# A change to a kernel

A Trainium2 kernel in Tile for eight cores. Each change is traced through the code before it is run; then its result is given, and at the end why.

## The inputs

From the reference program:

~~~python
kernel_name = 'mk_sandwich_d1_jaxref_r8_65a3ac'
~~~

The reference program's inputs, by name, type and shape, before any split over the cores:

~~~text
L0_attn_x: bfloat16 [8, 512, 128]
L0_attn_Wq: bfloat16 [128, 128]
L0_attn_bq: bfloat16 [128]
L0_attn_Wk: bfloat16 [128, 128]
L0_attn_bk: bfloat16 [128]
L0_attn_Wv: bfloat16 [128, 128]
L0_attn_bv: bfloat16 [128]
L0_attn_Wo: bfloat16 [128, 128]
L0_attn_bo: bfloat16 [128]
L0_attn_attn_scale: bfloat16 [1]
L0_ffn_gate_w: bfloat16 [16, 128]
L0_ffn_gate_b: bfloat16 [16]
L0_ffn_We1: bfloat16 [16, 128, 64]
L0_ffn_be1: bfloat16 [16, 64]
L0_ffn_We2: bfloat16 [16, 64, 128]
L0_ffn_be2: bfloat16 [16, 128]
L0_ffn_We3: bfloat16 [16, 128, 64]
L0_ffn_be3: bfloat16 [16, 64]
L0_ffn_ws1: bfloat16 [128, 128]
L0_ffn_bs1: bfloat16 [128]
L0_ffn_ws2: bfloat16 [128, 128]
L0_ffn_bs2: bfloat16 [128]
L0_ffn_ws3: bfloat16 [128, 128]
L0_ffn_bs3: bfloat16 [128]
~~~

## The kernel

This version passes the check below. Lines that stand in the diff are not repeated here, as marked.

~~~python
from concourse import mybir, bass
from concourse.masks import make_identity
F32 = mybir.dt.float32
BF16 = mybir.dt.bfloat16
ALU = mybir.AluOpType
ACT = mybir.ActivationFunctionType
# ... lines 7 to 12 stand in the diff
    nc = tc.nc
    I = {k.replace("L0_", ""): v for k, v in ins.items()}
    out = outs[0]
    V, S, G, T = nc.vector, nc.scalar, nc.gpsimd, nc.tensor
    with tc.sbuf_pool(name="const", bufs=1) as cp, tc.sbuf_pool(name="pt", bufs=6) as ptp, tc.sbuf_pool(
        name="ffn", bufs=5
    ) as fp, tc.sbuf_pool(name="small", bufs=2) as sp, tc.psum_pool(name="ps_s", bufs=2) as pss, tc.psum_pool(
        name="ps_o", bufs=1
    ) as pso, tc.psum_pool(name="ps_m", bufs=3) as psm:
        def s_tile():
            return pss.tile([P, 2, 512], F32, name="s_p")
        def m_tile(shape, dt, name):
# ... lines 25 to 94 stand in the diff
        qT = cp.tile([P, 512], BF16, name="qT")
        kb = cp.tile([P, 512], BF16, name="kb")
        kz = cp.tile([P, 16, 512], BF16, name="kz")
# ... lines 98 to 104 stand in the diff
            st = sp.tile([P, n, 6], F32, name=f"st_{tag}{n}")
            mv = sp.tile([P, n, 2], F32, name=f"mv_{tag}{n}")
            for i in range(n):
                V.bn_stats(out=st[:, i, :], in_=src(i))
            for i in range(n):
                V.bn_aggr(out=mv[:, i, :], in_=st[:, i, :])
            return mv
        def rstd(mv, n, tag):
            rs = sp.tile([P, n], F32, name=f"rs_{tag}{n}")
            V.tensor_scalar(out=rs[:], in0=mv[:, :, 1], scalar1=EPS, scalar2=None, op0=ALU.add)
            G.tensor_tensor(out=rs[:], in0=rs[:], in1=mhalf[:, 0:n], op=ALU.pow)
            return rs
        def ts_norm(eng, o, i, mv, rs, t):
            eng.tensor_scalar(out=o, in0=i, scalar1=mv[:, t, 0:1], scalar2=rs[:, t : t + 1], op0=ALU.subtract, op1=ALU.mult)
        def prologue():
            mv = sp.tile([P, 4, 2], F32, name="mv_a")
            st = sp.tile([P, 4, 6], F32, name="st_a")
            rs = sp.tile([P, 4], F32, name="rs_a")
            xTv = lambda w: xT[:, 2 * w : 2 * w + 2, :].rearrange("p t q -> p (t q)")
            wT_p = m_tile([P, 2, P], BF16, "wT_p")
            for i in range(2):
                T.transpose(out=wT_p[:, i, :], in_=wraw[:, i, :], identity=ident[:])
            S.copy(out=wT[:, 0:2, :], in_=wT_p[:])
            c_p = m_tile([P, 1], BF16, "c_p")
            T.transpose(out=c_p[:], in_=rows[:, 0:P], identity=ident[0:1, 0:1])
            for w in (1, 0):
                for t in (2 * w, 2 * w + 1):
                    V.bn_stats(out=st[:, t, :], in_=x[:, t, :])
                for t in (2 * w, 2 * w + 1):
                    V.bn_aggr(out=mv[:, t, :], in_=st[:, t, :])
                sl = slice(2 * w, 2 * w + 2)
                V.tensor_scalar(out=rs[:, sl], in0=mv[:, sl, 1], scalar1=EPS, scalar2=None, op0=ALU.add)
                G.tensor_tensor(out=rs[:, sl], in0=rs[:, sl], in1=mhalf[:, 0:2], op=ALU.pow)
            V.tensor_copy(bqc[:], c_p[:])
            V.tensor_copy(scf[:], scb[:])
            V.tensor_scalar(out=bqs[:], in0=bqc[:], scalar1=scf[:], scalar2=None, op0=ALU.mult)
            for w in (1, 0):
                for t in (2 * w, 2 * w + 1):
                    ts_norm(V, xn[:, t, :], x[:, t, :], mv, rs, t)
                xT_p = m_tile([P, 2, P], BF16, "xT_p")
                for t in (2 * w, 2 * w + 1):
                    T.transpose(out=xT_p[:, t - 2 * w, :], in_=xn[:, t, :], identity=ident[:])
                if w == 1:
                    V.tensor_copy(xT[:, 2:4, :], xT_p[:])
                    k_p = m_tile([P, 256], F32, "k_p")
                    T.matmul(out=k_p[:], lhsT=wT[:, 0, :], rhs=xTv(1), start=True, stop=True)
                    V.tensor_copy(kb[:, 256:512], k_p[:])
                    q_p = m_tile([P, 256], F32, "q_p")
                    T.matmul(out=q_p[:], lhsT=wT[:, 1, :], rhs=xTv(1), start=True, stop=True)
                    S.activation(out=qT[:, 256:512], in_=q_p[:], func=ACT.Identity, scale=scf[:], bias=bqs[:])
                else:
                    S.copy(out=xT[:, 0:2, :], in_=xT_p[:])
            wv_p = m_tile([P, P], BF16, "wv_p")
            T.transpose(out=wv_p[:], in_=wraw[:, 2, :], identity=ident[:])
            S.copy(out=wT[:, 2, :], in_=wv_p[:])
            k_p = m_tile([P, 256], F32, "k_p")
            T.matmul(out=k_p[:], lhsT=wT[:, 0, :], rhs=xTv(0), start=True, stop=True)
            S.copy(out=kb[:, 0:256], in_=k_p[:])
# ... lines 163 to 170 stand in the diff
        def values(w):
            v_p = m_tile([P, 2, P], F32, "v_p")
            for i in range(2):
# ... lines 174 to 181 stand in the diff
            ts = []
            for kt in kts:
                nq = len([q for q in qts if q <= kt])
                hpb = 512 // (nq * P)
                for h0 in range(0, 16, 2 * hpb):
                    t = Tile_()
                    t.qts, t.q0, t.kt, t.nq, t.w, t.hpb, t.h0 = qts, qts[0], kt, nq, nq * P, hpb, h0
                    t.diag, t.pool, t.lag = kt in qts, pool_mask, lag
                    t.first, t.last = not ts, False
                    t.stop = kt == kts[-1]
                    ts.append(t)
            ts[-1].last = True
            return ts
        def scores(t):
            s_p = s_tile()
            for hh in range(2 * t.hpb):
                T.matmul(
                    out=s_p[:, hh // t.hpb, (hh % t.hpb) * t.w : (hh % t.hpb + 1) * t.w],
                    lhsT=kz[:, t.h0 + hh, t.kt * P : (t.kt + 1) * P],
                    rhs=qT[:, t.q0 * P : t.q0 * P + t.w],
                    start=True,
                    stop=True,
                )
            t.pt = ptp.tile([P, 2, 512], BF16, name="pt")
            S.activation(out=t.pt[:], in_=s_p[:], func=ACT.Exp)
        def mask(t):
            if not t.diag:
                return
            n = 2 * t.hpb
# ... lines 211 to 220 stand in the diff
        def av(t):
            if t.first:
                o_now[0] = pso.tile([P, len(t.qts), 16, 9], F32, name="o_p")
            o_p = o_now[0]
            start = t.first
            for hh in range(2 * t.hpb):
                for q in range(t.nq):
                    c = (hh % t.hpb) * t.w + q * P
                    T.matmul(
                        out=o_p[:, q, t.h0 + hh, :],
                        lhsT=t.pt[:, hh // t.hpb, c : c + P],
                        rhs=va[:, t.kt, t.h0 + hh, :],
                        start=start,
                        stop=t.stop,
                        skip_group_check=True,
                    )
                    start = False
            return o_p if t.last else None
        x1 = cp.tile([P, 4, P], F32, name="x1")
        ytile = cp.tile([P, 4, P], BF16, name="ytile")
        def post(qts, o_p, tail):
            n = len(qts)
            q0 = qts[0]
            ntok = n * P
            tw = slice(q0, q0 + n)
            rec = sp.tile([P, n, 16], F32, name=f"rec{n}")
            V.reciprocal(out=rec[:], in_=o_p[:, :, :, 8])
            att = sp.tile([P, n, P], BF16, name=f"att{n}")
            for i in range(n):
                V.tensor_tensor(
                    out=att[:, i, :].rearrange("p (h d) -> p h d", d=8),
                    in0=o_p[:, i, :, 0:8],
                    in1=rec[:, i, :].unsqueeze(2).to_broadcast([P, 16, 8]),
                    op=ALU.mult,
                )
            yield
            aT_p = m_tile([P, n, P], BF16, "aT_p")
            for i in range(n):
                T.transpose(out=aT_p[:, i, :], in_=att[:, i, :], identity=ident[:])
            aT = sp.tile([P, n, P], BF16, name=f"aT{n}")
            V.tensor_copy(aT[:], aT_p[:])
# ... lines 262 to 269 stand in the diff
            x1s = sp.tile([P, n, P], F32, name=f"x1s{n}")
            for i, t in enumerate(qts):
                V.scalar_tensor_tensor(out=x1s[:, i, :], in0=y_p[:, i, :], scalar=rs[:, i : i + 1], in1=x[:, t, :], op0=ALU.mult, op1=ALU.add)
            mrs = sp.tile([P, n], F32, name=f"mrs{n}")
            G.tensor_tensor(out=mrs[:], in0=mv[:, :, 0], in1=rs[:], op=ALU.mult)
            mv = stats(lambda i: x1s[:, i, :], qts, "c")
            rs = rstd(mv, n, "c")
            yield
            xn2 = sp.tile([P, n, P], BF16, name=f"xn2{n}")
            for i, t in enumerate(qts):
                ts_norm(V, xn2[:, i, :], x1s[:, i, :], mv, rs, i)
                G.tensor_scalar(out=x1[:, t, :], in0=x1s[:, i, :], scalar1=mrs[:, i : i + 1], scalar2=None, op0=ALU.subtract)
            yield
            x2_p = m_tile([P, n, P], BF16, "x2_p")
# ... lines 284 to 290 stand in the diff
            for i in range(n):
                T.matmul(out=l_p[:, i, :], lhsT=x2T[:, i, :], rhs=gwT[:], start=True, stop=True)
            nmx = sp.tile([P, n], F32, name=f"nmx{n}")
            V.tensor_reduce(out=nmx[:], in_=l_p[:], axis=AX.X, op=ALU.max, negate=True)
            ex = sp.tile([P, n, 16], F32, name=f"ex{n}")
            sm = sp.tile([P, n], F32, name=f"sm{n}")
# ... lines 297 to 352 stand in the diff
                V.scalar_tensor_tensor(out=sc[:, i, :], in0=gbb[:], scalar=sm[:, i : i + 1], in1=ex[:, i, :], op0=ALU.mult, op1=ALU.add)
            s4 = sc[:].rearrange("p n (g u v) -> p (n g) u v", u=2, v=2)
            hi = sp.tile([P, 4 * n, 2], F32, name=f"hi{n}")
            V.tensor_tensor(out=hi[:], in0=s4[:, :, :, 0], in1=s4[:, :, :, 1], op=ALU.max)
            su = sp.tile([P, 4 * n, 2], F32, name=f"su{n}")
            V.tensor_tensor(out=su[:], in0=s4[:, :, :, 0], in1=s4[:, :, :, 1], op=ALU.add)
            gsum = sp.tile([P, 4 * n], F32, name=f"gsum{n}")
            V.tensor_tensor(out=gsum[:], in0=hi[:, :, 0], in1=hi[:, :, 1], op=ALU.add)
            su1 = sp.tile([P, 4 * n], F32, name=f"su1{n}")
            V.tensor_tensor(out=su1[:], in0=su[:, :, 0], in1=su[:, :, 1], op=ALU.max)
            V.tensor_tensor(out=gsum[:], in0=gsum[:], in1=su1[:], op=ALU.max)
            cmp = sp.tile([P, n, 4, 4], F32, name=f"cmp{n}")
            for i in range(n):
                gi = gsum[:, 4 * i : 4 * i + 4]
                V.tensor_tensor(
                    out=cmp[:, i], in0=gi.unsqueeze(1).to_broadcast([P, 4, 4]), in1=gi.unsqueeze(2).to_broadcast([P, 4, 4]), op=ALU.is_gt
                )
            rank = sp.tile([P, 4 * n], F32, name=f"rank{n}")
            V.reduce_sum(out=rank[:], in_=cmp[:].rearrange("p n a b -> p (n a) b"), axis=AX.X)
# ... lines 372 to 378 stand in the diff
            m8 = sp.tile([P, n, 8], F32, name=f"m8{n}")
            for i in range(n):
                V.max(out=m8[:, i, :], in_=sc[:, i, :])
                G.tensor_scalar(out=ex[:, i, :], in0=ex[:, i, :], scalar1=rsm[:, i : i + 1], scalar2=None, op0=ALU.mult)
# ... lines 383 to 409 stand in the diff
            rs = rstd(mv, n, "d")
            yield
            zt = sp.tile([P, n, P], F32, name=f"zt{n}")
# ... lines 413 to 458 stand in the diff
                if i < 3:
                    kz_late(4 * i + 4)
# ... lines 461 to 492 stand in the diff
~~~

## The check

Each version is built for the chip and then run in the instruction-level simulator with its race detector on. The run must end, and the outputs must be finite and agree with the reference within bounds. A version can fail by a data race, a semaphore race, a deadlock, NaN or inf, wrong values, a read of memory that it has not written, or a refusal by the build. The simulator fills memory that was never written with NaN and refuses most reads of bytes that still belong to an earlier tile. Tile gives a tile its slot at its first write; tiles of one tag take their slots in the order in which the code first writes them, while other ready work may be reordered; a deadlock over slots is found when the kernel is built.

## Change 1, to the kernel above

~~~diff
--- before.py
+++ after.py
@@ -7,6 +7,8 @@
 AX = mybir.AxisListType
 P = 128
 EPS = 1e-5
+SHIFT = 0.25
+PLAN = {8: [(0, 1)], 9: [(0, 1)], 10: [(0, 1)], 11: [(0, 1)], 12: [(0, 1)], 14: [(0, 1)], 15: [(0, 1), (1, 1)], 16: [(0, 1), (1, 1)], 17: [(0, 1), (1, 1)], 18: [(0, 1), (1, 1)], 19: [(0, 1), (1, 1)]}
 def input_shard_spec():
     return {"L0_attn_x": (("core_a", "core_b", "hbm"), None, None)}
 def kernel(tc, ins, outs):
@@ -25,70 +27,74 @@
             return psm.tile(shape, dt, name=name, tag="m")
         S.preload_act_table_set("exp_and_others")
         x = cp.tile([P, 4, P], BF16, name="x")
-        xsrc = I["attn_x"][0].rearrange("(t p) c -> p t c", p=P)
-        nc.sync.dma_start(out=x[:, 2:4, :], in_=xsrc[:, 2:4, :])
+        xsrc = I["attn_x"][0].rearrange("(t h p) c -> h p t c", h=2, p=64)
         wraw = cp.tile([P, 4, P], BF16, name="wraw")
-        for i, n in enumerate(["Wk", "Wq"]):
-            S.dma_start(out=wraw[:, i, :], in_=I["attn_" + n][:, :])
-        nc.sync.dma_start(out=x[:, 0:2, :], in_=xsrc[:, 0:2, :])
-        brow = cp.tile([1, P], BF16, name="brow")
-        bo_row = cp.tile([1, P], BF16, name="bo_row")
+        nc.sync.dma_start(out=x[0:64, 2:4, :], in_=xsrc[1, :, 2:4, :])
+        S.dma_start(out=x[64:128, 2:4, :], in_=xsrc[0, :, 2:4, :])
+        nc.sync.dma_start(out=wraw[:, 0, :], in_=I["attn_Wk"][:, :])
+        S.dma_start(out=wraw[:, 1, :], in_=I["attn_Wq"][:, :])
+        nc.sync.dma_start(out=x[0:64, 0:2, :], in_=xsrc[1, :, 0:2, :])
+        nc.sync.dma_start(out=x[64:128, 0:2, :], in_=xsrc[0, :, 0:2, :])
         rows = cp.tile([1, 2 * P], BF16, name="rows")
         nc.sync.dma_start(out=rows[:, 0:P], in_=I["attn_bq"][:].unsqueeze(0))
         scb = cp.tile([P, 1], BF16, name="scb")
         nc.sync.dma_start(out=scb[:], in_=I["attn_attn_scale"][:].partition_broadcast(P))
         nc.sync.dma_start(out=wraw[:, 2, :], in_=I["attn_Wv"][:, :])
-        bvc = cp.tile([P, 1], BF16, name="bvc")
         nc.sync.dma_start(out=rows[:, P : 2 * P], in_=I["attn_bv"][:].unsqueeze(0))
         nc.sync.dma_start(out=wraw[:, 3, :], in_=I["attn_Wo"][:, :])
+        brow = cp.tile([1, P], BF16, name="brow")
         nc.sync.dma_start(out=brow[:], in_=I["attn_bo"][:].unsqueeze(0))
         gw = cp.tile([16, P], BF16, name="gw")
         nc.sync.dma_start(out=gw[:], in_=I["ffn_gate_w"][:, :])
-        we1 = cp.tile([P, 16, 64], BF16, name="we1")
-        we3 = cp.tile([P, 16, 64], BF16, name="we3")
-        we2 = cp.tile([P, 8, P], BF16, name="we2")
-        nc.sync.dma_start(out=we1[:], in_=I["ffn_We1"][:, :, :].rearrange("e c i -> c e i"))
-        bf = cp.tile([P, P], BF16, name="bf")
-        G.memset(bf[:], 0.0)
-        nc.sync.dma_start(out=bf[0:8, :], in_=I["ffn_be1"][:, :].rearrange("(m e) i -> m (e i)", e=2))
-        nc.sync.dma_start(out=bf[8:16, :], in_=I["ffn_be3"][:, :].rearrange("(m e) i -> m (e i)", e=2))
-        nc.sync.dma_start(out=bf[16:17, :], in_=I["ffn_bs1"][:].unsqueeze(0))
-        nc.sync.dma_start(out=bf[17:18, :], in_=I["ffn_bs3"][:].unsqueeze(0))
+        we = cp.tile([P, 2304], BF16, name="we")
+        brows = cp.tile([1, 2304], BF16, name="brows")
+        wecol = lambda a, b: we[:, a:b].rearrange("c (e i) -> c e i", i=64)
+        nc.sync.dma_start(out=wecol(0, 1024), in_=I["ffn_We1"][:, :, :].rearrange("e c i -> c e i"))
+        nc.sync.dma_start(out=brows[:, 0:1024], in_=I["ffn_be1"][:, :].rearrange("e i -> (e i)").unsqueeze(0))
+        nc.sync.dma_start(out=wecol(1024, 2048), in_=I["ffn_We3"][:, :, :].rearrange("e c i -> c e i"))
+        nc.sync.dma_start(out=brows[:, 1024:2048], in_=I["ffn_be3"][:, :].rearrange("e i -> (e i)").unsqueeze(0))
+        nc.sync.dma_start(out=we[:, 2048:2176], in_=I["ffn_ws1"][:, :])
+        nc.sync.dma_start(out=we[:, 2176:2304], in_=I["ffn_ws3"][:, :])
+        nc.sync.dma_start(out=brows[:, 2048:2176], in_=I["ffn_bs1"][:].unsqueeze(0))
+        nc.sync.dma_start(out=brows[:, 2176:2304], in_=I["ffn_bs3"][:].unsqueeze(0))
         gbb = cp.tile([P, 16], BF16, name="gbb")
         nc.sync.dma_start(out=gbb[:], in_=I["ffn_gate_b"][:].partition_broadcast(P))
-        nc.sync.dma_start(out=we3[:], in_=I["ffn_We3"][:, :, :].rearrange("e c i -> c e i"))
-        ws = cp.tile([P, 3, P], BF16, name="ws")
-        for i, n in enumerate(["ws1", "ws3", "ws2"]):
-            nc.sync.dma_start(out=ws[:, i, :], in_=I["ffn_" + n][:, :])
+        ws2 = cp.tile([P, 2, P], BF16, name="ws2")
+        nc.sync.dma_start(out=ws2[:, 0, :], in_=I["ffn_ws2"][:, :])
+        we2 = cp.tile([P, 8, P], BF16, name="we2")
         nc.sync.dma_start(out=we2[:], in_=I["ffn_We2"][:, :, :].rearrange("(m e) i d -> (e i) m d", e=2))
-        be2 = cp.tile([P, P], BF16, name="be2")
+        be2 = cp.tile([P, 2, P], BF16, name="be2")
         G.memset(be2[:], 0.0)
-        nc.sync.dma_start(out=be2[0:16, :], in_=I["ffn_be2"][:, :])
-        nc.sync.dma_start(out=be2[16:17, :], in_=I["ffn_bs2"][:].unsqueeze(0))
+        nc.sync.dma_start(out=be2[0:16, 0, :], in_=I["ffn_be2"][:, :])
+        nc.sync.dma_start(out=be2[16:17, 0, :], in_=I["ffn_bs2"][:].unsqueeze(0))
         ident = cp.tile([P, P], BF16, name="ident")
         make_identity(nc, ident[:])
         ones_row = cp.tile([1, P], BF16, name="ones_row")
         V.memset(ones_row[:], 1.0)
+        bo_row = cp.tile([1, P], BF16, name="bo_row")
+        bvc = cp.tile([P, 1], BF16, name="bvc")
+        cneg = cp.tile([P, P], BF16, name="cneg")
+        V.memset(cneg[:], -1.0 / P)
+        cpos = cp.tile([1, P], BF16, name="cpos")
+        V.memset(cpos[:], 1.0 / (P * SHIFT))
         mhalf = cp.tile([P, 4], F32, name="mhalf")
         V.memset(mhalf[:], -0.5)
         def head_select(t, src, nk):
             G.affine_select(out=t, in_=src, pattern=[[-8, 16], [0, nk]], compare_op=ALU.is_ge, fill=0.0, base=0, channel_multiplier=1)
             G.affine_select(out=t, in_=t, pattern=[[8, 16], [0, nk]], compare_op=ALU.is_ge, fill=0.0, base=7, channel_multiplier=-1)
-        hm = cp.tile([P, 16], F32, name="hm")
+        hm = cp.tile([P, 16], BF16, name="hm")
         V.memset(hm[:], 1.0)
         head_select(hm[:].unsqueeze(2), hm[:].unsqueeze(2), 1)
         dmask = cp.tile([P, P], BF16, name="dmask")
         V.memset(dmask[:], 1.0)
-        V.memset(dmask[0:64, 64:128], 0.0)
-        for b in (0, 64):
-            sl = dmask[b : b + 64, b : b + 64]
-            G.affine_select(out=sl, in_=sl, pattern=[[1, 64]], compare_op=ALU.is_ge, fill=0.0, base=0, channel_multiplier=-1)
+        G.affine_select(out=dmask[:], in_=dmask[:], pattern=[[1, P]], compare_op=ALU.is_ge, fill=0.0, base=0, channel_multiplier=-1)
         va = cp.tile([P, 4, 16, 9], BF16, name="va")
         V.memset(va[:, :, :, 8:9], 1.0)
         cT = cp.tile([P, 4, P], BF16, name="cT")
         V.memset(cT[:], 1.0)
-        sel = cp.tile([P, 8, P], BF16, name="sel")
-        V.memset(sel[:], 1.0)
+        be2sc = cp.tile([P, 1], F32, name="be2sc")
+        V.memset(be2sc[:], 1.0)
+        V.memset(be2sc[0:16, :], 2.0)
         wT = cp.tile([P, 4, P], BF16, name="wT")
         xn = cp.tile([P, 4, P], BF16, name="xn")
         xT = cp.tile([P, 4, P], BF16, name="xT")
@@ -98,7 +104,6 @@
         scf = cp.tile([P, 1], F32, name="scf")
         bqc = cp.tile([P, 1], F32, name="bqc")
         bqs = cp.tile([P, 1], F32, name="bqs")
-        bcol = cp.tile([P, 18], F32, name="bcol")
         gwT = cp.tile([P, 16], BF16, name="gwT")
         def stats(src, tiles, tag):
             n = len(tiles)
@@ -163,8 +168,6 @@
             q_p = m_tile([P, 256], F32, "q_p")
             T.matmul(out=q_p[:], lhsT=wT[:, 1, :], rhs=xTv(0), start=True, stop=True)
             S.activation(out=qT[:, 0:256], in_=q_p[:], func=ACT.Identity, scale=scf[:], bias=bqs[:])
-            selv = sel[:].rearrange("e m (h i) -> e (m h) i", i=64)
-            G.affine_select(out=selv, in_=selv, pattern=[[1, 16], [0, 64]], compare_op=ALU.is_equal, fill=0.0, base=0, channel_multiplier=-1)
             for kt in (1, 0):
                 cs = slice(kt * P, kt * P + P)
                 head_select(kz[:, :, cs], kb[:, cs].unsqueeze(1).to_broadcast([P, 16, P]), P)
@@ -174,8 +177,12 @@
                 T.matmul(out=v_p[:, i, :], lhsT=xT[:, 2 * w + i, :], rhs=wT[:, 2, :], start=True, stop=True)
             V.tensor_copy(va[:, 2 * w : 2 * w + 2, :, 0:8], v_p[:].rearrange("p t (h d) -> p t h d", d=8))
         def kz_late(h0):
-            for h in range(h0, h0 + 4):
-                V.tensor_scalar(out=kz[:, h, 256:512], in0=kb[:, 256:512], scalar1=hm[:, h : h + 1], scalar2=None, op0=ALU.mult)
+            V.tensor_tensor(
+                out=kz[:, h0 : h0 + 4, 256:512],
+                in0=kb[:, 256:512].unsqueeze(1).to_broadcast([P, 4, 256]),
+                in1=hm[:, h0 : h0 + 4].unsqueeze(2).to_broadcast([P, 4, 256]),
+                op=ALU.mult,
+            )
         class Tile_:
             pass
         def tiles_of(qts, kts, pool_mask, lag):
@@ -211,10 +218,7 @@
             d = (t.kt - t.q0) * P
             dg = t.pt[:].rearrange("p j (i q) -> p (j i) q", i=t.hpb)[:, :, d : d + P]
             if t.pool:
-                for b in (0, 64):
-                    sl = dg[b : b + 64, :, b : b + 64]
-                    G.affine_select(out=sl, in_=sl, pattern=[[0, n], [1, 64]], compare_op=ALU.is_ge, fill=0.0, base=0, channel_multiplier=-1)
-                G.memset(dg[0:64, :, 64:128], 0.0)
+                G.affine_select(out=dg, in_=dg, pattern=[[0, n], [1, P]], compare_op=ALU.is_ge, fill=0.0, base=0, channel_multiplier=-1)
             else:
                 V.tensor_tensor(out=dg, in0=dg, in1=dmask[:].unsqueeze(1).to_broadcast([P, n, P]), op=ALU.mult)
         o_now = [None]
@@ -262,8 +266,8 @@
             yield
             y_p = m_tile([P, n, P], F32, "y_p")
             for i in range(n):
-                T.matmul(out=y_p[:, i, :], lhsT=aT[:, i, :], rhs=wT[:, 3, :], start=True, stop=False)
-                T.matmul(out=y_p[:, i, :], lhsT=ones_row[:], rhs=bo_row[:], start=False, stop=True)
+                T.matmul(out=y_p[:, i, :], lhsT=ones_row[:], rhs=bo_row[:], start=True, stop=False)
+                T.matmul(out=y_p[:, i, :], lhsT=aT[:, i, :], rhs=wT[:, 3, :], start=False, stop=True)
             mv = stats(lambda i: y_p[:, i, :], qts, "b")
             rs = rstd(mv, n, "b")
             yield
@@ -284,7 +288,7 @@
             for i in range(n):
                 T.transpose(out=x2_p[:, i, :], in_=xn2[:, i, :], identity=ident[:])
             x2T = sp.tile([P, n, P], BF16, name=f"x2T{n}")
-            V.tensor_copy(x2T[:], x2_p[:])
+            V.tensor_scalar(out=x2T[:], in0=x2_p[:], scalar1=SHIFT, scalar2=None, op0=ALU.add)
             x2f = x2T[:].rearrange("p t q -> p (t q)")
             yield
             l_p = m_tile([P, n, 16], F32, "l_p")
@@ -297,56 +301,47 @@
             last_exp = None
             for i in range(n):
                 last_exp = S.activation(out=ex[:, i, :], in_=l_p[:, i, :], func=ACT.Exp, bias=nmx[:, i : i + 1], accum_out=sm[:, i : i + 1])
-            mg = 512 // ntok
+            k = 4 // n
+            groups = list(range(0, 8, k))
             g = sp.tile([P, 8, ntok], BF16, name=f"g{n}")
             gs = sp.tile([P, 1, ntok], BF16, name=f"gs{n}")
-            w1 = lambda m: ws[:, 0, :] if m == 8 else we1[:, 2 * m : 2 * m + 2, :].rearrange("p e i -> p (e i)")
-            w3 = lambda m: ws[:, 1, :] if m == 8 else we3[:, 2 * m : 2 * m + 2, :].rearrange("p e i -> p (e i)")
-            def glu(m0, k):
-                hb = s_tile() if tail else None
-                h1 = hb[:, 0, 0 : k * ntok] if tail else m_tile([P, k * ntok], F32, "h1")[:]
-                b0 = 16 if m0 == 8 else m0
-                T.matmul(
-                    out=h1.rearrange("p (m q) -> p m q", m=k),
-                    lhsT=bf[:, :],
-                    rhs=ident[:, b0 : b0 + k].unsqueeze(2).to_broadcast([P, k, ntok]),
-                    start=True,
-                    stop=False,
-                    skip_group_check=True,
-                )
+            def hidden(m0, c0, k):
+                h = m_tile([P, k, ntok], F32, "h")
                 for i in range(k):
-                    T.matmul(out=h1[:, i * ntok : (i + 1) * ntok], lhsT=w1(m0 + i), rhs=x2f, start=False, stop=True, skip_group_check=True)
-                h3 = hb[:, 1, 0 : k * ntok] if tail else m_tile([P, k * ntok], F32, "h3")[:]
+                    T.matmul(out=h[:, i, :], lhsT=we[:, c0 + i * P : c0 + i * P + P], rhs=x2f, start=True, stop=True)
+                return h
+            def act(h, k):
+                t_ = fp.tile([P, k, ntok], BF16, name=f"t_{k}")
+                if tail:
+                    si = S.activation(out=t_[:], in_=h, func=ACT.Silu)
+                    tc.add_manual_dep(si.ins, last_exp.ins.name, mybir.DependencyInfo(mybir.DependencyClass.NoSync, mybir.DependencyReason.DATA))
+                    return t_
+                S.activation(out=t_[:], in_=h, func=ACT.Tanh, scale=0.5)
+                u_ = fp.tile([P, k, ntok], BF16, name=f"u_{k}")
+                V.scalar_tensor_tensor(out=u_[:], in0=t_[:], scalar=1.0, in1=h, op0=ALU.add, op1=ALU.mult)
+                return u_
+            def shared():
+                h = hidden(8, 2048, 2)
+                V.tensor_tensor(out=gs[:], in0=h[:, 1:2, :], in1=act(h[:, 0:1, :], 1)[:], op=ALU.mult)
+            def glu(m0):
+                h1 = hidden(m0, m0 * P, k)
+                u_ = act(h1[:], k)
+                h3 = hidden(m0, 1024 + m0 * P, k)
+                V.tensor_tensor(out=u_[:], in0=h3[:], in1=u_[:], op=ALU.mult)
+                return u_
+            def weigh(m0, u):
+                cb = m_tile([P, k, ntok], BF16, "cb")
                 for i in range(k):
-                    T.matmul(out=h3[:, i * ntok : (i + 1) * ntok], lhsT=w3(m0 + i), rhs=x2f, start=True, stop=True, skip_group_check=True)
-                t_ = fp.tile([P, k * ntok], BF16, name="t_")
-                u_ = t_
-                if tail:
-                    si = S.activation(out=t_[:], in_=h1, func=ACT.Silu, scale=2.0)
-                    tc.add_manual_dep(si.ins, last_exp.ins.name, mybir.DependencyInfo(mybir.DependencyClass.NoSync, mybir.DependencyReason.DATA))
-                else:
-                    S.activation(out=t_[:], in_=h1, func=ACT.Tanh)
-                    u_ = fp.tile([P, k * ntok], BF16, name="u_")
-                    V.scalar_tensor_tensor(out=u_[:], in0=t_[:], scalar=1.0, in1=h1, op0=ALU.add, op1=ALU.mult)
-                o_ = gs if m0 == 8 else fp.tile([P, k, ntok], BF16, name="o_")
-                for i in range(k):
-                    sl = slice(i * ntok, (i + 1) * ntok)
-                    b3 = 17 if m0 == 8 else 8 + m0 + i
-                    V.scalar_tensor_tensor(out=o_[:, i, :], in0=h3[:, sl], scalar=bcol[:, b3 : b3 + 1], in1=u_[:, sl], op0=ALU.add, op1=ALU.mult)
-                return o_
-            def weigh(m0, k, u):
-                cb = m_tile([P, k, ntok], F32, "cb")
-                for i in range(k):
-                    T.matmul(out=cb[:, i, :], lhsT=sel[:, m0 + i, :], rhs=cTf, start=True, stop=True)
-                c = cb
-                if tail:
-                    c = fp.tile([P, k, ntok], BF16, name="c_")
-                    S.copy(out=c[:], in_=cb[:])
-                V.tensor_tensor(out=g[:, m0 : m0 + k, :], in0=c[:], in1=u[:], op=ALU.mult)
-            cTf = cT[:, tw, :].rearrange("e t q -> e (t q)")
+                    e = 2 * (m0 + i)
+                    for j in range(n):
+                        T.transpose(
+                            out=cb[:, i, j * P : (j + 1) * P],
+                            in_=comb[:, j, e : e + 2].unsqueeze(2).to_broadcast([P, 2, 64]),
+                            identity=ident[:],
+                        )
+                V.tensor_tensor(out=g[:, m0 : m0 + k, :], in0=cb[:], in1=u[:], op=ALU.mult)
             us = {}
-            pairs = list(range(0, 8, mg))
-            glu(8, 1)
+            shared()
             yield
             sc = sp.tile([P, n, 16], F32, name=f"sc{n}")
             for i in range(n):
@@ -372,7 +367,9 @@
             V.tensor_scalar(out=rank[:], in0=rank[:], scalar1=2.0, scalar2=-1e30, op0=ALU.is_ge, op1=ALU.mult)
             rsm = sp.tile([P, n], F32, name=f"rsm{n}")
             V.reciprocal(out=rsm[:], in_=sm[:])
-            us[pairs[0]] = glu(pairs[0], mg)
+            if not tail:
+                V.tensor_scalar(out=rsm[:], in0=rsm[:], scalar1=0.5, scalar2=None, op0=ALU.mult)
+            us[0] = glu(0)
             yield
             scg = sc[:].rearrange("p n (g e) -> p (n g) e", g=4)
             V.tensor_tensor(out=scg, in0=scg, in1=rank[:].unsqueeze(2).to_broadcast([P, 4 * n, 4]), op=ALU.add)
@@ -383,27 +380,23 @@
             comb = sp.tile([P, n, 16], BF16, name=f"comb{n}")
             for i in range(n):
                 V.scalar_tensor_tensor(out=comb[:, i, :], in0=sc[:, i, :], scalar=m8[:, i, 1:2], in1=ex[:, i, :], op0=ALU.is_ge, op1=ALU.mult)
-            us[pairs[1]] = glu(pairs[1], mg)
-            yield
-            yield
-            cT_p = m_tile([16, n, P], BF16, "cT_p")
-            for i in range(n):
-                T.transpose(out=cT_p[:, i, :], in_=comb[:, i, :], identity=ident[:])
-            V.tensor_copy(cT[0:16, tw, :], cT_p[:])
-            yield
-            for m0 in pairs[2:]:
-                us[m0] = glu(m0, mg)
-                weigh(pairs[m0 // mg - 2], mg, us[pairs[m0 // mg - 2]])
+            yield
+            for i, m0 in enumerate(groups):
+                weigh(m0, us[m0])
+                if i == 0:
+                    cT_p = m_tile([16, n, P], BF16, "cT_p")
+                    for j in range(n):
+                        T.transpose(out=cT_p[:, j, :], in_=comb[:, j, :], identity=ident[:])
+                    S.copy(out=cT[0:16, tw, :], in_=cT_p[:])
+                if i + 1 < len(groups) and groups[i + 1] not in us:
+                    us[groups[i + 1]] = glu(groups[i + 1])
                 yield
-            for m0 in pairs[-2:]:
-                weigh(m0, mg, us[m0])
-                yield
-            yield
             z_p = m_tile([P, n, P], F32, "z_p")
+            h = 0 if tail else 1
             for i in range(n):
                 tt = slice(i * P, (i + 1) * P)
-                T.matmul(out=z_p[:, i, :], lhsT=gs[:, 0, tt], rhs=ws[:, 2, :], start=True, stop=False)
-                T.matmul(out=z_p[:, i, :], lhsT=cT[:, q0 + i, :], rhs=be2[:], start=False, stop=False)
+                T.matmul(out=z_p[:, i, :], lhsT=gs[:, 0, tt], rhs=ws2[:, h, :], start=True, stop=False)
+                T.matmul(out=z_p[:, i, :], lhsT=cT[:, q0 + i, :], rhs=be2[:, h, :], start=False, stop=False)
                 for m in range(8):
                     T.matmul(out=z_p[:, i, :], lhsT=g[:, m, tt], rhs=we2[:, m, :], start=False, stop=(m == 7))
             mv = stats(lambda i: z_p[:, i, :], qts, "d")
@@ -413,46 +406,64 @@
             for i in range(n):
                 ts_norm(V, zt[:, i, :], z_p[:, i, :], mv, rs, i)
             V.tensor_tensor(out=ytile[:, tw, :], in0=zt[:], in1=x1[:, tw, :], op=ALU.add)
+        def fold_bias(w, bias):
+            n = w.shape[1]
+            f_p = m_tile([P, n], F32, "f_p")
+            T.matmul(out=f_p[:], lhsT=cneg[:], rhs=w, start=True, stop=bias is None)
+            if bias is not None:
+                T.matmul(out=f_p[:], lhsT=cpos[:], rhs=bias, start=False, stop=True)
+            V.tensor_tensor(out=w, in0=f_p[:], in1=w, op=ALU.add)
         def weights2():
             w2_p = m_tile([P, P], BF16, "w2_p")
             T.transpose(out=w2_p[:], in_=wraw[:, 3, :], identity=ident[:])
-            c_p = m_tile([P, 36], BF16, "c_p")
+            c_p = m_tile([P, 18], BF16, "c_p")
             T.transpose(out=c_p[:, 0:16], in_=gw[:, :], identity=ident[0:16, 0:16])
-            T.transpose(out=c_p[:, 16:34], in_=bf[0:18, :], identity=ident[0:18, 0:18])
-            T.transpose(out=c_p[:, 34:35], in_=rows[:, P : 2 * P], identity=ident[0:1, 0:1])
+            T.transpose(out=c_p[:, 16:17], in_=rows[:, P : 2 * P], identity=ident[0:1, 0:1])
             V.tensor_copy(wT[:, 3, :], w2_p[:])
-            V.tensor_copy(bvc[:], c_p[:, 34:35])
+            V.tensor_copy(bvc[:], c_p[:, 16:17])
             V.tensor_copy(gwT[:], c_p[:, 0:16])
-            V.tensor_copy(bcol[:], c_p[:, 16:34])
             yield
             bo_p = m_tile([1, P], F32, "bo_p")
             T.matmul(out=bo_p[:], lhsT=bvc[:], rhs=wT[:, 3, :], start=True, stop=False)
             T.matmul(out=bo_p[:], lhsT=ones_row[:, 0:1], rhs=brow[:], start=False, stop=True)
             V.tensor_copy(bo_row[:], bo_p[:])
-            V.tensor_scalar(out=bf[0:18, :], in0=bf[0:18, :], scalar1=0.5, scalar2=None, op0=ALU.mult)
-            w = we1[:].rearrange("p e i -> p (e i)")
-            V.tensor_scalar(out=w, in0=w, scalar1=0.5, scalar2=None, op0=ALU.mult)
-            V.tensor_scalar(out=ws[:, 0, :], in0=ws[:, 0, :], scalar1=0.5, scalar2=None, op0=ALU.mult)
+            fold_bias(gwT[:], None)
+            yield
+            for c in range(0, 2304, 512):
+                e = min(c + 512, 2304)
+                fold_bias(we[:, c:e], brows[:, c:e])
+                yield
+            G.tensor_scalar(out=ws2[:, 1, :], in0=ws2[:, 0, :], scalar1=0.5, scalar2=None, op0=ALU.mult)
+            G.tensor_scalar(out=be2[:, 1, :], in0=be2[:, 0, :], scalar1=be2sc[:], scalar2=None, op0=ALU.mult)
             yield
         ET = mybir.EngineType
-        every = [cp.tile([P, 8, 2, P], BF16, name=f"every{i}") for i in range(2)]
-        with tc.collective(replica_groups=[list(range(8))], shared_outs=[e[:] for e in every], sems=2) as cc, tc.manual_schedule(
+        wins = ([2, 3], [1], [0])
+        every = [cp.tile([P, 8, len(w), P], BF16, name=f"every{i}") for i, w in enumerate(wins)]
+        with tc.collective(replica_groups=[list(range(8))], shared_outs=[e[:] for e in every], sems=3) as cc, tc.manual_schedule(
             engines={ET.PE, ET.DVE, ET.Pool, ET.Activation}
         ):
             incs = {}
-            def send(k, qts):
-                n = len(qts)
-                src = ytile[:, qts[0] : qts[0] + n, :].rearrange("p t c -> p (t c)")
+            def send(k):
+                src = ytile[:, wins[k][0] : wins[k][-1] + 1, :].rearrange("p t c -> p (t c)")
                 dst = every[k][:].rearrange("p b t c -> p b (t c)")
                 incs[k] = cc.remote_dma_broadcast_einops(dst, src, remote_sem=cc.sems[k], repeat="R p f -> S p R f")
-            def store(k, qts):
+            def store(k):
                 cc.wait_inc(cc.sems[k], incs[k], acquire=[every[k][:]])
-                for i, t in enumerate(qts):
-                    nc.sync.dma_start(out=out[:, t * P : (t + 1) * P, :].rearrange("b p c -> p b c"), in_=every[k][:, :, i, :])
+                for i, t in enumerate(wins[k]):
+                    o = out[:, t * P : (t + 1) * P, :].rearrange("b p c -> p b c")
+                    nc.sync.dma_start(out=o[64:128], in_=every[k][0:64, :, i, :])
+                    S.dma_start(out=o[0:64], in_=every[k][64:128, :, i, :])
             prologue()
-            tl = tiles_of([2, 3], [3, 2], False, 2) + tiles_of([0, 1], [3, 1, 0, 2], True, 3)
+            tl = tiles_of(wins[0], [3, 2], False, 2) + tiles_of(wins[1], [3, 1, 2], True, 3) + tiles_of(wins[2], [3, 0, 1, 2], True, 3)
             END = object()
-            pa, pb, w2 = None, None, weights2()
+            w2 = weights2()
+            posts = []
+            done = [False] * 3
+            def step(k, count=1):
+                for _ in range(count):
+                    if not done[k] and next(posts[k], END) is END:
+                        done[k] = True
+                        send(k)
             kz_late(0)
             queue = []
             for i, t in enumerate(tl):
@@ -461,32 +472,24 @@
                 scores(t)
                 if i in (0, 3):
                     values(1 if i == 0 else 0)
-                if i in (4, 5):
-                    next(w2)
-                if pa is not None:
-                    next(pa, END)
+                if 4 <= i <= 11:
+                    next(w2, END)
+                for k, c in PLAN.get(i, ()):
+                    step(k, c)
                 if i:
                     mask(tl[i - 1])
                 queue.append((i, t))
                 while queue and i - queue[0][0] >= queue[0][1].lag:
                     o_p = av(queue.pop(0)[1])
                     if o_p is not None:
-                        pa = post([2, 3], o_p, False)
+                        posts.append(post(wins[len(posts)], o_p, False))
             mask(tl[-1])
             while queue:
                 o_p = av(queue.pop(0)[1])
-                next(pa, END)
-            pb = post([0, 1], o_p, True)
-            sent = done_a = False
-            while True:
-                done_b = next(pb, END) is END
-                if not done_a:
-                    done_a = next(pa, END) is END
-                if done_a and not sent:
-                    send(0, [2, 3])
-                    sent = True
-                if done_b:
-                    break
-            store(0, [2, 3])
-            send(1, [0, 1])
-            store(1, [0, 1])
+            posts.append(post(wins[2], o_p, True))
+            while not done[2]:
+                step(2)
+                step(0)
+                step(1)
+            for k in range(3):
+                store(k)
~~~

### Trace

1. Hunks in order.
 - New `SHIFT`, `PLAN`.
 - `x` is loaded by 64-row halves, swapped. `we1`/`we3`/`ws`/`bf`/`sel`/`bcol` give way to `we` [P,2304], `brows`, `ws2`, two-plane `be2`, `cneg`, `cpos`, `be2sc`. `hm` becomes BF16 and `dmask` one triangle.
 - `kz_late` is one broadcast multiply; `mask` is one select.
 - `y_p` matmuls are reordered; `x2T` gains SHIFT.
 - `glu`, `weigh` and `shared` are rewritten on PSUM tag "m" and `fp` tags `t_k`, `u_k`.
 - `weights2` folds means and biases into `we` and `gwT`.
 - There are three windows, three semaphores, three posts, and stores by halves.

2. Does the swapped load fit the mask? Partitions 0:64 now hold original rows 64..127, and 64:128 hold rows 0..63. The old mask kept key ≤ query inside each 64 block, let queries 0:64 see keys 64:128, and zeroed keys 0:64 against queries 64:128. In new positions the first half's queries see only their own triangle and the second half's queries see all of the first half. That is one 128-wide triangle, which `pattern=[[1, P]]`, multiplier -1, gives. Stores undo the swap: `o[64:128]` from `every[k][0:64]`, `o[0:64]` from `[64:128]`. Consistent.

3. Fold algebra. `cneg` (-1/128) times w gives minus the column mean in every row; `cpos` = 1/32 adds bias/32. With x2 = xn + 0.25 and xn summing to zero over channels, 0.25·128·bias/32 = bias, and the centred part adds nothing. Both constants are exact in BF16. `f_p` at 512 F32 is one bank. `V.tensor_tensor(out=w, in0=f_p[:], in1=w...)` has one PSUM input and one SBUF input, which the Trainium skill's PSUM page allows. The folded gate is rounded to BF16 again, a rounding that could flip a near-tied expert; it is of the size of the existing BF16 rounding of `xn2`, so it stays a small risk.

4. Factors of two. Non-tail: tanh(h/2)+1 times h is 2·silu. `rsm` is halved, so routed `g` is right; `gs` is doubled and meets `ws2[:,1]` = half. `cT[0:16]` is halved and meets `be2[:,1]` rows 0:16 doubled by `be2sc`; row 16 keeps factor 1 with the ones row of `cT`. Tail: Silu directly, plane 0 throughout. Correct.

5. Layouts. `hidden(8,2048,2)` yields ws1 then ws3. For n=2, k=2 and for n=1, k=4: both [P,512] F32, one bank. In `weigh`, the transpose of `comb[:, j, e:e+2]` broadcast to 2×64 puts expert e in rows 0:64 and e+1 in rows 64:128, matching `we2`'s `(e i)`. The moved `c_p[:,16:17]` transpose has one 2-byte element per row; the skill's PSUM page says the pair partner becomes zero, and that lands in column 17, unused. The 3-D transpose input is a form whose builder check is not printed; the free size is 128 as required.

6. Tile counts. wins[0] gives 4+2 tiles, i = 0..5; wins[1] with kts [3,1,2] gives 6, i = 6..11; wins[2] gives 8, i = 12..19. `pso` has one buffer: does a later first `av` precede the earlier read of `o_p`? Group 0's last `av` is at i=7 (lag 2); `PLAN[8]` emits post 0's reciprocal and `att` reads; group 1's first `av` is at 9. Group 1 ends at 14; `PLAN[15]` steps post 1 before the queue loop, where group 2's first `av` is. Both edges hold, with one trip or none to spare. `posts[1]` exists before `PLAN[15]` uses it. `ptp` holds at most four or five of six.

7. Weights in time. `weights2` steps: i=4 makes `wT[:,3]`; 5 `bo_row` and the gate fold; 6..10 the five chunks; 11 the half planes. Post 0 takes step 3 (`y_p`) at i=10, step 7 (`l_p`, `shared`) at 15, and the `z_p` step later. Each producer precedes its reader in program order. `brows`, `we` and `be2` are filled by the printed DMAs and memset.

8. Tag "m", three slots, in-order engines. Tiles that live over a yield are `y_p` and `z_p`. At i=17 post 1 writes `y_p`; at i=18 post 0 step 10 writes `cb`, `cT_p`, `h1`, `h3` before post 1 reads `y_p`. Under a fixed rotation `h1` would need `y_p`'s slot. Slots, however, come from a free pool at first write: `cb` is read by V before `h1`, so its slot returns. Worst case, third tail trip: post 2 `y_p` and post 0 `z_p` are live while post 1 runs `glu(0)`. One slot is left; `h1`'s last reader, the `u_` operation, is emitted before `h3`'s first matmul. No step needs two live tiles of its own: `cb` ends before `cT_p`, and `l_p`'s reads end before `shared`. No cycle follows.

9. SBUF tags. n=1 names are used by posts 1 and 2 only, one tile each, with `bufs=2`. `t_k`/`u_k` have five buffers; one `u_` is pending per post. Growth is roughly ten to twenty KiB, mostly n=1 tags, `fp` and `brows`; the three `every` tiles total the same 8 KiB.

10. Tail. Post 0 has done 11 of 15 steps and post 1 five of 13, so sends fall at trips 4, 8 and 13; `done[k]` stops further stepping. All three are sent before `store`. `S.dma_start` in `store` is new on Activation: the read of `every[k]` is tied to `wait_inc(..., acquire=[every[k][:]])`, a tracked access. Each window has its own semaphore, so no other window's increments can meet its wait. On ACT in the tail every Tanh comes before every Silu; the switch to Silu costs a table load only.

11. `kz_late`: at i<3 it fills heads 4i+4..4i+7, ahead of tile i+1; BF16 `hm` holds exact 0 and 1. `out`, `in0`, `in1` are all [P,4,256]. `hidden`, `shared`, `weigh` keep their own local `h`, `i`, `k`, so the later `h = 0 if tail else 1` disturbs nothing.

12. Weighing: no certain fault was found. The riskiest new access is the reuse of "m" slots while `y_p` and `z_p` are held; it closes on free-slot allocation and on the `u_` read standing before `hidden(m0, 1024 + m0 * P, k)`. Remaining doubts are the broadcast transpose at build and gate rounding. The forecast is a pass.

Verdict before the run: it passes the check (chance of passing: 70 in 100).

### Result

The version was refused by the build.

~~~text
AssertionError: matmul: the stationary operand (lhsT) lowers to [[32, 128], [1, 2], [0, 64]], which must be a [K, M] pattern with exactly one free dimension (got 3 dims including the partition dim); slice or rearrange lhsT so its free dims merge (the compiler back end: "RHS AP can only have one free dimension")
~~~

## Trying a fix

Step 5 left the transpose's input form open. The build requires a stationary operand with one free dimension, and names [[32, 128], [1, 2], [0, 64]]. In `weigh`, `comb[:, j, e : e + 2].unsqueeze(2).to_broadcast([P, 2, 64])` has exactly that shape: row step 32 (n = 2, so 2 x 16 elements), two experts at step 1, and 64 repeats at step 0. Steps 1 and 0 cannot merge, so a slice or `rearrange` of that view does not help. Change 1 set it off by replacing the `sel` matmul with this transpose. A repair has to supply 128 stationary columns at one step. Repeating each value in SBUF once per post does so, and keeps the full-width transpose and one output access per token tile. No other printed transpose or `lhsT` has a broadcast.

~~~diff
--- before.py
+++ after.py
@@ -337,5 +337,5 @@
                         T.transpose(
                             out=cb[:, i, j * P : (j + 1) * P],
-                            in_=comb[:, j, e : e + 2].unsqueeze(2).to_broadcast([P, 2, 64]),
+                            in_=cx[:, j, e : e + 2, :].rearrange("p e i -> p (e i)"),
                             identity=ident[:],
                         )
@@ -379,6 +379,8 @@
                 G.tensor_scalar(out=ex[:, i, :], in0=ex[:, i, :], scalar1=rsm[:, i : i + 1], scalar2=None, op0=ALU.mult)
             comb = sp.tile([P, n, 16], BF16, name=f"comb{n}")
+            cx = sp.tile([P, n, 16, 64], BF16, name=f"cx{n}")
             for i in range(n):
                 V.scalar_tensor_tensor(out=comb[:, i, :], in0=sc[:, i, :], scalar=m8[:, i, 1:2], in1=ex[:, i, :], op0=ALU.is_ge, op1=ALU.mult)
+                V.tensor_copy(cx[:, i, :, :], comb[:, i, :].unsqueeze(2).to_broadcast([P, 16, 64]))
             yield
             for i, m0 in enumerate(groups):
~~~

In `cx` the last dimension is dense, so two experts merge into 128 columns at step 1, with expert e in output rows 0:64 and e+1 in 64:128 as before. The copy is issued before the yield that precedes `weigh`. The new tags take 8 KiB and 4 KiB per partition with two buffers each, and posts 1 and 2 need one `cx1` each. The refusal may have hidden a later slot or value fault, which is the main risk. Chance of passing: 77 in 100.

The patched version passed the check.

The run confirms that dense columns in `cx` satisfy the build, and the rest of change 1 passes; nothing was run on a chip. The patch cures the fault, giving up 12 KiB per partition and one Vector copy per token tile. "A repair has to supply 128 stationary columns at one step" is false, as is "a slice ... does not help": within `weigh`, `comb[:, j, e : e + 1]` broadcast to 64 has one free dimension, so by the message's rule two 64-column transposes could serve.

## Why change 1 failed

The Trainium skill's TensorE page gives a transpose as `out = in.T @ identity` and a matmul as `lhsT.T @ rhs`, so `in_` is the stationary operand. That it may have exactly one free dimension comes from the message. Two free dimensions with counts above one merge only where the outer step equals the inner step times its count. Before the change, the broadcast `ident[:, b0 : b0 + k].unsqueeze(2).to_broadcast([P, k, ntok])` was the moving operand, and the `sel[:, m0 + i, :]` and `comb[:, i, :]` operands had one free dimension.

On a chip. The build refuses this version, so no program exists and nothing reaches a chip.

The trace in hindsight. Step 5 reached the right line and left it open: "The 3-D transpose input is a form whose builder check is not printed; the free size is 128 as required." It counted 2 × 64 = 128 elements but did not ask which matmul operand `in_` becomes or whether its dimensions merge. Step 12 then named the broadcast transpose as a doubt and still forecast a pass at 70.

The printed code offered a contrast. Stationary operands such as `lhsT=we[:, c0 + i * P : c0 + i * P + P]` and `in_=comb[:, j, :]` have one free dimension, and the removed broadcast of `ident` stood on `rhs`.

The trip counts in steps 6, 8 and 10 and the slot counts for the posts recount correctly. The build did not reach those questions in the failing version; the patched version keeps the same schedule and passed. Step 12's choice of the riskiest access, the "m" slots, was misplaced.

Three details of the trace are wrong without bearing on the result. Step 8 puts post 0's writes at i = 18 before post 1 reads `y_p`, but `stats` already reads it at i = 17; only the last read, for `x1s`, follows those writes. Step 8's "No step needs two live tiles of its own" overlooks the first step of `weights2`, which writes `w2_p` and `c_p` before either is read; it runs at i = 4, when no post exists yet, so three slots suffice. Step 11 calls `k` local to `weigh`, but `weigh` and `glu` read the `k` of `post`, which is not assigned again, so nothing is disturbed.

To carry over. When a change feeds a transpose or a matmul's `lhsT` (outside DoubleRow) with a broadcast or reshaped view, write out its step and count pairs and check that the free dims merge into one, since the build allows the stationary operand only one there.
